# Adjacency build: low one-hots split between ScalarE and GpSimd in groups of four, products from all eight PSUM banks staged to SBUF by ScalarE, window list moved into zT

A Trainium2 kernel in raw Bass, reviewed for correctness before it was run.

## The reference

~~~python
import numpy as np
import jax
import jax.numpy as jnp
def _softmax(x, axis=-1):
    return jax.nn.softmax(x, axis=axis)
def _gelu(x):
    return jax.nn.gelu(x, approximate=True)
def _silu(x):
    return jax.nn.silu(x)
def _sigmoid(x):
    return jax.nn.sigmoid(x)
def _layernorm(x, axis=-1, eps=1e-05):
    m = jnp.mean(x, axis=axis, keepdims=True)
    v = jnp.var(x, axis=axis, keepdims=True)
    return (x - m) / jnp.sqrt(v + eps)
def _scatter_add(tgt, idx, src, axis=0):
    return tgt.at[idx].add(src)
def _segment_sum(src, seg, n):
    return jax.ops.segment_sum(src, seg, n)
kernel_name = 'mk_gnn_resnorm_d4_gnn_r32_c13470'
def setup_inputs(seed: int=0):
    np.random.seed(seed)
    _w = jnp.asarray
    def _rec_inputs():
        import jax
        import jax.numpy as jnp
        _gk = jax.random.key(seed)
        x = -0.0003713 + 1 * jax.random.normal(jax.random.fold_in(_gk, 1), (3125, 128), jnp.float32)
        src = jax.random.randint(jax.random.fold_in(_gk, 2), (100000,), 0, 3125, jnp.int32)
        dst = jax.random.randint(jax.random.fold_in(_gk, 3), (100000,), 0, 3125, jnp.int32)
        _o = jnp.argsort(dst, stable=True)
        src = src[_o]
        dst = dst[_o]
        edge_type_8 = jax.random.randint(jax.random.fold_in(_gk, 13), (100000,), 0, 8, jnp.int32)
        return (x, src, dst, edge_type_8)
    x, src, dst, edge_type_8 = _rec_inputs()
    def _L0_gnn_setup():
        import jax, jax.numpy as jnp
        import numpy as np
        N = 3125
        E = 50000
        D = 128
        EPS = 1e-05
        def _layer_norm(h, g, b):
            mu = jnp.mean(h, axis=-1, keepdims=True)
            var = jnp.mean((h - mu) ** 2, axis=-1, keepdims=True)
            return (h - mu) * jax.lax.rsqrt(var + EPS) * g + b
        key = jax.random.key(seed)
        ks = jax.random.split(key, 6)
        x = jax.random.normal(ks[0], (N, D), dtype=jnp.float32)
        edge_row = jax.random.randint(ks[1], (E,), 0, N, dtype=jnp.int32)
        edge_col = jax.random.randint(ks[2], (E,), 0, N, dtype=jnp.int32)
        scale = 1.0 / np.sqrt(D)
        inp = {'x': x, 'edge_row': edge_row, 'edge_col': edge_col}
        for i, kk in zip((1, 2, 3), (ks[3], ks[4], ks[5])):
            inp[f'W{i}'] = jax.random.normal(kk, (D, D), dtype=jnp.float32) * scale
            inp[f'b{i}'] = jnp.zeros((D,), jnp.float32)
            inp[f'g{i}'] = jnp.ones((D,), jnp.float32)
            inp[f'beta{i}'] = jnp.zeros((D,), jnp.float32)
        return inp
    _L0_gnn_all = _L0_gnn_setup()
    _L0_gnn_in = {k: v for k, v in _L0_gnn_all.items() if k in ('W1', 'b1', 'g1', 'beta1', 'W2', 'b2', 'g2', 'beta2', 'W3', 'b3', 'g3', 'beta3')}
    del _L0_gnn_all
    def _L1_gnn_setup():
        import jax, jax.numpy as jnp
        import numpy as np
        N_NODES = 50000
        key = jax.random.key(seed)
        k1, k2, k3, k4 = jax.random.split(key, 4)
        x = jax.random.normal(k1, (N_NODES, 128), dtype=jnp.float32)
        edge_index = jax.random.randint(k2, (2, 25000), 0, N_NODES, dtype=jnp.int64)
        W = jax.random.normal(k3, (128, 128), dtype=jnp.float32) * (1.0 / np.sqrt(128))
        b = jax.random.normal(k4, (128,), dtype=jnp.float32) * 0.01
        return {'x': x, 'edge_index': edge_index, 'W': W, 'b': b}
    _L1_gnn_all = _L1_gnn_setup()
    _L1_gnn_in = {k: v for k, v in _L1_gnn_all.items() if k in ('W', 'b')}
    del _L1_gnn_all
    def _L2_gnn_setup():
        import jax, jax.numpy as jnp
        import numpy as np
        BN_EPS = 1e-05
        def _batchnorm(h, gamma, beta):
            mu = jnp.mean(h, axis=0)
            var = jnp.mean((h - mu) ** 2, axis=0)
            return (h - mu) * jax.lax.rsqrt(var + BN_EPS) * gamma + beta
        key = jax.random.key(seed)
        ks = jax.random.split(key, 8)
        N, E, D = (50000, 25000, 128)
        x = jax.random.normal(ks[0], (N, D), dtype=jnp.float32)
        edge_index = jax.random.randint(ks[1], (2, E), 0, N, dtype=jnp.int64)
        s1 = 1.0 / np.sqrt(D)
        W1 = jax.random.uniform(ks[2], (D, D), jnp.float32, -s1, s1)
        b1 = jax.random.uniform(ks[3], (D,), jnp.float32, -s1, s1)
        W2 = jax.random.uniform(ks[4], (D, D), jnp.float32, -s1, s1)
        b2 = jax.random.uniform(ks[5], (D,), jnp.float32, -s1, s1)
        g1 = jnp.ones((D,), jnp.float32)
        beta1 = jnp.zeros((D,), jnp.float32)
        g2 = jnp.ones((D,), jnp.float32)
        beta2 = jnp.zeros((D,), jnp.float32)
        eps = jnp.array([0.1], jnp.float32)
        return {'x': x, 'edge_index': edge_index, 'eps': eps, 'W1': W1, 'b1': b1, 'g1': g1, 'beta1': beta1, 'W2': W2, 'b2': b2, 'g2': g2, 'beta2': beta2}
    _L2_gnn_all = _L2_gnn_setup()
    _L2_gnn_in = {k: v for k, v in _L2_gnn_all.items() if k in ('eps', 'W1', 'b1', 'g1', 'beta1', 'W2', 'b2', 'g2', 'beta2')}
    del _L2_gnn_all
    def _L3_gnn_setup():
        import jax, jax.numpy as jnp
        import numpy as np
        NUM_RELS = 8
        def rgcn_layer(x, src, dst, etype, W, W_root, b, num_rels):
            N = x.shape[0]
            do = W.shape[-1]
            h = jnp.einsum('ni,rio->rno', x, W)
            msg = h[etype, src]
            seg = dst * num_rels + etype
            sums = jax.ops.segment_sum(msg, seg, num_segments=N * num_rels)
            cnt = jax.ops.segment_sum(jnp.ones(msg.shape[0], x.dtype), seg, num_segments=N * num_rels)
            mean = sums / jnp.maximum(cnt, 1.0)[:, None]
            agg = mean.reshape(N, num_rels, do).sum(axis=1)
            return agg + x @ W_root + b
        key = jax.random.key(seed)
        ks = jax.random.split(key, 10)
        N, E = (50000, 18750)
        di, dh, do, R = (128, 256, 128, NUM_RELS)
        x = jax.random.normal(ks[0], (N, di), dtype=jnp.float32)
        edge_index = jax.random.randint(ks[1], (2, E), 0, N, dtype=jnp.int64)
        edge_type = jax.random.randint(ks[2], (E,), 0, R, dtype=jnp.int64)
        s1 = 1.0 / np.sqrt(di)
        s2 = 1.0 / np.sqrt(dh)
        W1 = jax.random.normal(ks[3], (R, di, dh), dtype=jnp.float32) * s1
        root1 = jax.random.normal(ks[4], (di, dh), dtype=jnp.float32) * s1
        b1 = jnp.zeros((dh,), jnp.float32)
        W2 = jax.random.normal(ks[5], (R, dh, do), dtype=jnp.float32) * s2
        root2 = jax.random.normal(ks[6], (dh, do), dtype=jnp.float32) * s2
        b2 = jnp.zeros((do,), jnp.float32)
        return {'x': x, 'edge_index': edge_index, 'edge_type': edge_type, 'W1': W1, 'root1': root1, 'b1': b1, 'W2': W2, 'root2': root2, 'b2': b2}
    _L3_gnn_all = _L3_gnn_setup()
    _L3_gnn_in = {k: v for k, v in _L3_gnn_all.items() if k in ('W1', 'root1', 'b1', 'W2', 'root2', 'b2')}
    del _L3_gnn_all
    return {'x': x, 'src': src, 'dst': dst, 'edge_type_8': edge_type_8, 'L0_gnn_W1': _L0_gnn_in['W1'], 'L0_gnn_b1': _L0_gnn_in['b1'], 'L0_gnn_g1': _L0_gnn_in['g1'], 'L0_gnn_beta1': _L0_gnn_in['beta1'], 'L0_gnn_W2': _L0_gnn_in['W2'], 'L0_gnn_b2': _L0_gnn_in['b2'], 'L0_gnn_g2': _L0_gnn_in['g2'], 'L0_gnn_beta2': _L0_gnn_in['beta2'], 'L0_gnn_W3': _L0_gnn_in['W3'], 'L0_gnn_b3': _L0_gnn_in['b3'], 'L0_gnn_g3': _L0_gnn_in['g3'], 'L0_gnn_beta3': _L0_gnn_in['beta3'], 'L1_gnn_W': _L1_gnn_in['W'], 'L1_gnn_b': _L1_gnn_in['b'], 'L2_gnn_eps': _L2_gnn_in['eps'], 'L2_gnn_W1': _L2_gnn_in['W1'], 'L2_gnn_b1': _L2_gnn_in['b1'], 'L2_gnn_g1': _L2_gnn_in['g1'], 'L2_gnn_beta1': _L2_gnn_in['beta1'], 'L2_gnn_W2': _L2_gnn_in['W2'], 'L2_gnn_b2': _L2_gnn_in['b2'], 'L2_gnn_g2': _L2_gnn_in['g2'], 'L2_gnn_beta2': _L2_gnn_in['beta2'], 'L3_gnn_W1': _L3_gnn_in['W1'], 'L3_gnn_root1': _L3_gnn_in['root1'], 'L3_gnn_b1': _L3_gnn_in['b1'], 'L3_gnn_W2': _L3_gnn_in['W2'], 'L3_gnn_root2': _L3_gnn_in['root2'], 'L3_gnn_b2': _L3_gnn_in['b2']}
def reference(x, src, dst, edge_type_8, L0_gnn_W1, L0_gnn_b1, L0_gnn_g1, L0_gnn_beta1, L0_gnn_W2, L0_gnn_b2, L0_gnn_g2, L0_gnn_beta2, L0_gnn_W3, L0_gnn_b3, L0_gnn_g3, L0_gnn_beta3, L1_gnn_W, L1_gnn_b, L2_gnn_eps, L2_gnn_W1, L2_gnn_b1, L2_gnn_g1, L2_gnn_beta1, L2_gnn_W2, L2_gnn_b2, L2_gnn_g2, L2_gnn_beta2, L3_gnn_W1, L3_gnn_root1, L3_gnn_b1, L3_gnn_W2, L3_gnn_root2, L3_gnn_b2):
    import jax
    import jax.numpy as jnp
    def _L0_gnn_ref(x, W1, b1, g1, beta1, W2, b2, g2, beta2, W3, b3, g3, beta3, edge_row, edge_col):
        import jax, jax.numpy as jnp
        import numpy as np
        N = 3125
        E = 50000
        D = 128
        EPS = 1e-05
        def _layer_norm(h, g, b):
            mu = jnp.mean(h, axis=-1, keepdims=True)
            var = jnp.mean((h - mu) ** 2, axis=-1, keepdims=True)
            return (h - mu) * jax.lax.rsqrt(var + EPS) * g + b
        n = x.shape[0]
        loops = jnp.arange(n, dtype=edge_row.dtype)
        row = jnp.concatenate([edge_row, loops])
        col = jnp.concatenate([edge_col, loops])
        deg = jax.ops.segment_sum(jnp.ones(row.shape[0], dtype=x.dtype), row, num_segments=n)
        dinv = jnp.where(deg > 0, jax.lax.rsqrt(deg), 0.0)
        w = dinv[row] * dinv[col]
        def gcn_layer(h, W, b, g, beta):
            h = h @ W
            msg = w[:, None] * h[col]
            h = jax.ops.segment_sum(msg, row, num_segments=n) + b
            return jax.nn.relu(_layer_norm(h, g, beta))
        h = gcn_layer(x, W1, b1, g1, beta1)
        h = gcn_layer(h, W2, b2, g2, beta2)
        h = gcn_layer(h, W3, b3, g3, beta3)
        return h
    def _L1_gnn_ref(x, edge_index, W, b):
        import jax, jax.numpy as jnp
        import numpy as np
        N_NODES = 50000
        n = x.shape[0]
        loops = jnp.arange(n, dtype=edge_index.dtype)
        src = jnp.concatenate([edge_index[0], loops])
        dst = jnp.concatenate([edge_index[1], loops])
        h = x @ W.T + b
        msgs = h[src]
        out = jax.ops.segment_sum(msgs, dst, num_segments=n)
        return out
    def _L2_gnn_ref(x, edge_index, eps, W1, b1, g1, beta1, W2, b2, g2, beta2):
        import jax, jax.numpy as jnp
        import numpy as np
        BN_EPS = 1e-05
        def _batchnorm(h, gamma, beta):
            mu = jnp.mean(h, axis=0)
            var = jnp.mean((h - mu) ** 2, axis=0)
            return (h - mu) * jax.lax.rsqrt(var + BN_EPS) * gamma + beta
        src, dst = (edge_index[0], edge_index[1])
        N = x.shape[0]
        aggr = jax.ops.segment_sum(x[src], dst, num_segments=N)
        out = (1.0 + eps) * x + aggr
        h = jax.nn.relu(_batchnorm(out @ W1 + b1, g1, beta1))
        h = jax.nn.relu(_batchnorm(h @ W2 + b2, g2, beta2))
        return h
    def _L3_gnn_ref(x, edge_index, edge_type, W1, root1, b1, W2, root2, b2):
        import jax, jax.numpy as jnp
        import numpy as np
        NUM_RELS = 8
        def rgcn_layer(x, src, dst, etype, W, W_root, b, num_rels):
            N = x.shape[0]
            do = W.shape[-1]
            h = jnp.einsum('ni,rio->rno', x, W)
            msg = h[etype, src]
            seg = dst * num_rels + etype
            sums = jax.ops.segment_sum(msg, seg, num_segments=N * num_rels)
            cnt = jax.ops.segment_sum(jnp.ones(msg.shape[0], x.dtype), seg, num_segments=N * num_rels)
            mean = sums / jnp.maximum(cnt, 1.0)[:, None]
            agg = mean.reshape(N, num_rels, do).sum(axis=1)
            return agg + x @ W_root + b
        src, dst = (edge_index[0], edge_index[1])
        h = rgcn_layer(x, src, dst, edge_type, W1, root1, b1, NUM_RELS)
        h = jax.nn.relu(h)
        return rgcn_layer(h, src, dst, edge_type, W2, root2, b2, NUM_RELS)
    edge_index = jnp.stack([src, dst])
    x = _layernorm(x + _L0_gnn_ref(x, L0_gnn_W1, L0_gnn_b1, L0_gnn_g1, L0_gnn_beta1, L0_gnn_W2, L0_gnn_b2, L0_gnn_g2, L0_gnn_beta2, L0_gnn_W3, L0_gnn_b3, L0_gnn_g3, L0_gnn_beta3, src, dst), axis=-1)
    x = _layernorm(x + _L1_gnn_ref(x, edge_index, L1_gnn_W, L1_gnn_b), axis=-1)
    x = _layernorm(x + _L2_gnn_ref(x, edge_index, L2_gnn_eps, L2_gnn_W1, L2_gnn_b1, L2_gnn_g1, L2_gnn_beta1, L2_gnn_W2, L2_gnn_b2, L2_gnn_g2, L2_gnn_beta2), axis=-1)
    x = _layernorm(x + _L3_gnn_ref(x, edge_index, edge_type_8, L3_gnn_W1, L3_gnn_root1, L3_gnn_b1, L3_gnn_W2, L3_gnn_root2, L3_gnn_b2), axis=-1)
    return x
_drawn_inputs = setup_inputs
def setup_inputs(seed=0):
    import zlib
    import numpy as np
    out = dict(_drawn_inputs(seed))
    spreads = {'L0_gnn_b1': (0.0, 0.1),
     'L0_gnn_g1': (1.0, 0.2),
     'L0_gnn_beta1': (0.0, 0.1),
     'L0_gnn_b2': (0.0, 0.1),
     'L0_gnn_g2': (1.0, 0.2),
     'L0_gnn_beta2': (0.0, 0.1),
     'L0_gnn_b3': (0.0, 0.1),
     'L0_gnn_g3': (1.0, 0.2),
     'L0_gnn_beta3': (0.0, 0.1),
     'L2_gnn_g1': (1.0, 0.2),
     'L2_gnn_beta1': (0.0, 0.1),
     'L2_gnn_g2': (1.0, 0.2),
     'L2_gnn_beta2': (0.0, 0.1),
     'L3_gnn_b1': (0.0, 0.1),
     'L3_gnn_b2': (0.0, 0.515)}
    factors = {'L1_gnn_b': 3.083, 'L2_gnn_b1': 8.0, 'L2_gnn_b2': 8.0}
    for name, (base, spread) in spreads.items():
        noise = np.random.default_rng([zlib.crc32(name.encode()), seed]).standard_normal(out[name].shape)
        drawn = base * np.exp(spread * noise) if base else spread * noise
        out[name] = jnp.asarray(drawn.astype(out[name].dtype))
    for name, factor in factors.items():
        out[name] = (out[name] * factor).astype(out[name].dtype)
    return out
~~~

## The kernel before

This version passed the check below.

Parts that the change does not touch are left out, as marked.

~~~python
from contextlib import ExitStack
import concourse.bass as bass
from concourse import mybir
ALU = mybir.AluOpType
ACT = mybir.ActivationFunctionType
AX = mybir.AxisListType
F32 = mybir.dt.float32
F16 = mybir.dt.float16
I32 = mybir.dt.int32
U32 = mybir.dt.uint32
P = 128
EPS = 1e-5
REL = 8
ROW_LOG2 = 7
WA = 8
WA_LOG2 = 3
GA = 2
WR = 64
WR_LOG2 = 6
REGS = 32
AHEAD = 4
class Lane:
    def __init__(self, sem):
        self.sem, self.count, self.program, self.seen = sem, 0, [], {}
    def wait(self, *tokens):
        for token in tokens:
            if token is None:
                continue
            sem, value = token
            if self.seen.get(id(sem), 0) < value:
                self.seen[id(sem)] = value
                self.program.append(lambda e, s=sem, v=value: e.wait_ge(s, v))
    def do(self, emit, *tokens):
        self.wait(*tokens)
        self.count += 1
        self.program.append(lambda e, f=emit, s=self.sem: f(e).then_inc(s, 1))
        return (self.sem, self.count)
    def quiet(self, emit, *tokens):
        self.wait(*tokens)
        self.program.append(lambda e, f=emit: f(e))
    def dma(self, out, in_, channel, *tokens, **how):
        self.wait(*tokens)
        channel[1] += 16
        self.program.append(lambda e, s=channel[0]: e.dma_start(out, in_, **how).then_inc(s, 16))
        return (channel[0], channel[1])
    def last(self):
        return (self.sem, self.count) if self.count else None
    def replay(self, e):
        for step in self.program:
            step(e)
def gnn_stack(nc, io, out):
    N, D = io["x"].shape
    E = io["src"].shape[0]
    NB = -(-N // P)
    NP = NB * P
    FULL = N // P
    TAILN = N - FULL * P
    T = -(-E // P)
    TB = -(-T // P)
    TFULL = (E // P) // P
    TROWS = E // P - TFULL * P
    TREST = E - (E // P) * P
    TLAST = T - TFULL * P
    JA = T + -(-N // WA) - 1
    JR = T + -(-N // WR) - 1
    H = io["L3_gnn_W1"].shape[2]
    HB = H // P
    CH = 512
    NCH = -(-NP // CH)
    chunk = [(c * CH, min(CH, NP - c * CH)) for c in range(NCH)]
    G = WR * REL // P
    GN = P // REL
    NW4 = NB * P // WR
    WPB = P // WR
    FX = 1024.0
    ctx = ExitStack()
    with ctx:
        def sem(name):
            return ctx.enter_context(nc.semaphore(name))
        def channel(name):
            return [sem(name), 0]
        def sb(name, shape, dt, where=None):
            return (where or ctx).enter_context(nc.sbuf_tensor(name, shape, dt))
        pe, dve, act, pool, sp = (Lane(sem(f"s_{n}")) for n in ("pe", "dve", "act", "pool", "sp"))
        pair = [ctx.enter_context(nc.psum_tensor(f"banks{i}", [P, 2 * CH], F32)) for i in range(4)]
        bank = [pair[i // 2][:, i % 2 * CH:(i % 2 + 1) * CH] for i in range(8)]
        ident = sb("ident", [P, P], F32)
        ident16 = sb("ident16", [P, P], F16)
        ones16 = sb("ones16", [P, 1], F16)
        ones_row = sb("ones_row", [1, P], F32)
        xres = sb("xres", [P, NB, D], F32)
        zT = sb("zT", [P, NP], F32)
        znode = zT[:, :].rearrange("p (b d) -> p b d", d=D)
        stats = sb("stats", [P, NB, 6], F32)
        mv = sb("mv", [P, NB, 2], F32)
        rstd = sb("rstd", [P, NB], F32)
        root = sb("root", [P, 2, NB], F32)
        nmr = sb("nmr", [P, NB], F32)
        small = sb("small", [P, 16], F32)
        smalli = sb("smalli", [P, 2], I32)
        rows = sb("rows", [P, 12, D], F32)
        colp = sb("colp", [P, 16], F32)
        scr_w = nc.dram_tensor("scr_windows", [1, JR], I32, kind="Internal").ap()
        scr_i = nc.dram_tensor("scr_index", [P, 2, JR], I32, kind="Internal").ap()
        scr_c = nc.dram_tensor("scr_code", [P, JR], F32, kind="Internal").ap()
        table1 = nc.dram_tensor("table1", [NP, 2 * D], F16, kind="Internal").ap()
        table2 = nc.dram_tensor("table2", [NP * REL, 2 * D], F16, kind="Internal").ap()
        m0 = pool.do(lambda e: e.memset(ident[:, :], 0.0))
        m1 = pool.do(lambda e: e.affine_select(out=ident[:, :], in_=ident[:, :], compare_op=ALU.not_equal,
                                               fill=1.0, base=0, pattern=[[-1, P]], channel_multiplier=1), m0)
        t_ident = pool.do(lambda e: e.tensor_copy(ident16[:, :], ident[:, :]), m1)
        pool.do(lambda e: e.memset(ones_row[:, :], 1.0))
        t_const = pool.do(lambda e: e.memset(ones16[:, :], 1.0))
        ch_x, ch_p = channel("ch_x"), channel("ch_param")
        m2 = dve.do(lambda e: e.memset(xres[:, FULL, :], 0.0))
        ROW = {}
        for k, name in enumerate(["L0_gnn_b1", "L0_gnn_g1", "L0_gnn_beta1", "L0_gnn_b2", "L0_gnn_g2",
                                  "L0_gnn_beta2", "L0_gnn_b3", "L0_gnn_g3", "L0_gnn_beta3", "L1_gnn_b",
                                  "L3_gnn_b2"]):
            ROW[name] = rows[:, k, :]
            act.dma(rows[:, k, :], io[name].rearrange("(a d) -> a d", a=1).broadcast_to([P, D]), ch_p)
        COL = {}
        for k, name in enumerate(["L2_gnn_b1", "L2_gnn_g1", "L2_gnn_beta1", "L2_gnn_b2", "L2_gnn_g2",
                                  "L2_gnn_beta2"]):
            COL[name] = colp[:, k:k + 1]
            act.dma(colp[:, k:k + 1], io[name].rearrange("(d a) -> d a", a=1), ch_p)
        for h in range(HB):
            act.dma(colp[:, 8 + h:9 + h], io["L3_gnn_b1"][h * P:h * P + P].rearrange("(d a) -> d a", a=1), ch_p)
        t_param = act.dma(colp[:, 10:11], io["L2_gnn_eps"].rearrange("(a d) -> a d", a=1).broadcast_to([P, 1]), ch_p)
        adj_ctx = ExitStack()
        adj = sb("adj", [P, NB, NP], F16, adj_ctx)
        own = ExitStack()
        flat = adj[:, :, :].rearrange("p b n -> p (b n)").bitcast(F32)
        carved = [0]
        def carve(shape, dt=F32):
            n = 1
            for k in shape[1:]:
                n *= k
            v = flat[0:shape[0], carved[0]:carved[0] + n]
            carved[0] += n
            shape = list(shape)
            if dt == F16:
                shape[-1] *= 2
            if dt != F32:
                v = v.bitcast(dt)
            if len(shape) == 3:
                v = v.rearrange("p (a b) -> p a b", b=shape[2])
            if len(shape) == 4:
                v = v.rearrange("p (a b c) -> p a b c", b=shape[2], c=shape[3])
            assert carved[0] <= NB * NP // 2
            return v
        nlo = zT[:, 0:JA]
        code = zT[:, JA:2 * JA]
        wcol = sb("wcol", [1, JA], I32, own)
        tab_i = carve([P, 3, TB, P], I32)
        prev_i = carve([P, TB], I32)
        steps = carve([P, JA])
        steps16 = carve([P, JA // 2], F16)
        ends = carve([P, 4, TB])
        tcol = carve([P, TB])
        tmp_i = carve([P, TB], I32)
        v_i = carve([P, 2, TB, P], I32)
        S_LO, S_HI, TYPE, D_LO, D_HI, TILE = 0, 1, 2, (3, 5), (4, 6), 7
        piece = carve([P, 8, TB, P // 2], F16)
        pick = carve([P, 4, CH // 2], F16)
        exp_f = carve([P, 6, CH])
        out_i = carve([P, 2, CH], I32)
        out_c = carve([P, CH])
        wrow_i = carve([1, CH], I32)
        free_end = NB * NP // 2
        t_zero_rest = pool.do(lambda e: e.memset(flat[:, carved[0]:free_end], 0.0))
        q0 = dve.do(lambda e: e.memset(tab_i[:, :, TFULL, :], 0))
        q1 = dve.do(lambda e: e.memset(tab_i[:, 1, TFULL, :], NP + 4095), q0)
        q2 = dve.do(lambda e: e.memset(prev_i[:, :], 0))
        ch_t = [channel(f"ch_tab{i}") for i in range(3)]
        t_tab = []
        for i, name in enumerate(["src", "dst", "edge_type_8"]):
            e1 = io[name]
            n0 = TFULL * P * P
            sp.dma(tab_i[:, i, 0:TFULL, :], e1[0:n0].rearrange("(b q e) -> q b e", q=P, e=P), ch_t[i])
            sp.dma(tab_i[0:TROWS, i, TFULL, :], e1[n0:n0 + TROWS * P].rearrange("(q e) -> q e", e=P), ch_t[i], q1)
            t_tab.append(sp.dma(tab_i[TROWS:TROWS + 1, i, TFULL, 0:TREST],
                                e1[n0 + TROWS * P:E].rearrange("(q e) -> q e", q=1), ch_t[i]))
        sp.dma(xres[:, 0:FULL, :], io["x"][0:FULL * P, :].rearrange("(b p) d -> p b d", p=P), ch_x)
        t_x = sp.dma(xres[0:TAILN, FULL, :], io["x"][FULL * P:N, :], ch_x, m2)
        ch_v = channel("ch_prev")
        dst2 = io["dst"][0:(E // P) * P].rearrange("(t e) -> t e", e=P)[:, P - 1:P]
        act.dma(prev_i[1:P, 0:1], dst2[0:P - 1, :], ch_v, q2, allow_slow_non_contiguous=True)
        for b in range(1, TB):
            n = min(P, T - b * P)
            t_prev = act.dma(prev_i[0:n, b:b + 1], dst2[b * P - 1:b * P - 1 + n, :], ch_v,
                             allow_slow_non_contiguous=True)
        i0 = pool.do(lambda e: e.iota(steps[:, :], pattern=[[1, JA]], base=0, channel_multiplier=0,
                                      allow_small_or_imprecise_dtypes=True))
        i1 = pool.do(lambda e: e.iota(tcol[:, :], pattern=[[P, TB]], base=0, channel_multiplier=1,
                                      allow_small_or_imprecise_dtypes=True))
        i2 = dve.do(lambda e: e.tensor_copy(steps16[:, :], steps[:, :]), i0)
        c0 = dve.last()
# ... lines 199 to 202 left out
        def low_high(v, lo, hi):
            a = dve.do(lambda e: e.tensor_scalar(v_i[:, 1, :, :], v, P - 1, None, ALU.bitwise_and), dve.last())
            dve.do(lambda e: e.tensor_copy(piece[:, lo, :, :], v_i[:, 1, :, :]), a)
            return dve.do(lambda e: e.tensor_tensor(piece[:, hi, :, :], v, v_i[:, 1, :, :], ALU.subtract), a)
        low_high(tab_i[:, 0, :, :], S_LO, S_HI)
        for k, lg in ((0, WA_LOG2), (1, WR_LOG2)):
# ... lines 209 to 213 left out
            a = dve.do(lambda e, k=k: e.scalar_tensor_tensor(out=ends[:, 2 * k + 1, :], in0=tmp_i[:, :], scalar=-1.0,
                                                             in1=tcol[:, :], op0=ALU.add, op1=ALU.add), a)
            a = dve.do(lambda e, k=k, W=(WA, WR)[k]: e.scalar_tensor_tensor(
                out=v_i[:, 0, :, :], in0=tile3, scalar=float(W), in1=tab_i[:, 1, :, :], op0=ALU.mult, op1=ALU.add), a)
            low_high(v_i[:, 0, :, :], D_LO[k], D_HI[k])
        t_ends = dve.do(lambda e: e.memset(ends[0:1, 1:4:2, 0:1], -1.0), dve.last())
# ... lines 220 to 225 left out
        for k, J in ((1, JR), (0, JA)):
            for a0 in range(0, J, CH):
                n = min(CH, J - a0)
                W = (WA, WR)[k]
                if k == 0:
                    sums_of = {0: [S_LO], 1: [S_HI], 2: [D_LO[0], D_HI[0]], 3: [TILE]}
                else:
                    sums_of = {0: [S_LO, S_HI], 1: [TYPE], 2: [D_LO[1], D_HI[1]], 3: [TILE]}
                for b in range(TB):
                    rws = P if b < TFULL else TLAST
                    s = npick % 2
                    u = dve.do(lambda e, s=s, k=k, b=b, a0=a0, n=n: e.tensor_scalar(
                        pick[:, 2 * s, 0:n], steps16[:, a0:a0 + n], ends[:, 2 * k, b:b + 1], None, ALU.is_le),
                        t_ends, i2, pick_free[s])
                    v = dve.do(lambda e, s=s, k=k, b=b, a0=a0, n=n: e.scalar_tensor_tensor(
                        out=pick[:, 2 * s + 1, 0:n], in0=steps16[:, a0:a0 + n], scalar=ends[:, 2 * k + 1, b:b + 1],
                        in1=pick[:, 2 * s, 0:n], op0=ALU.is_gt, op1=ALU.mult), u)
                    pe.wait(v, psum_free)
                    for i, kinds in sums_of.items():
                        for q in kinds:
                            f = lambda e, i=i, q=q, s=s, n=n, b=b, r=rws, kinds=kinds: e.matmul(
                                bank[i][:, 0:n], piece[0:r, q, b, :], pick[0:r, 2 * s + 1, 0:n],
                                start=(b == 0 and q == kinds[0]), stop=(b == TB - 1 and q == kinds[-1]))
                            if q == TILE:
                                w = pe.do(f)
                            else:
                                pe.quiet(f)
                    pick_free[s] = w
                    npick += 1
                st = steps[:, a0:a0 + n]
                PLACE, GE, IN, WIN, X, Y = (exp_f[:, i, 0:n] for i in range(6))
                dve.wait(w, dve.last())
                p_ = dve.do(lambda e, PLACE=PLACE, st=st, W=W, n=n: e.scalar_tensor_tensor(
                    out=PLACE, in0=st, scalar=-float(W), in1=bank[2][:, 0:n], op0=ALU.mult, op1=ALU.add))
                w_ = dve.do(lambda e, WIN=WIN, st=st, n=n: e.scalar_tensor_tensor(
                    out=WIN, in0=bank[3][:, 0:n], scalar=-1.0, in1=st, op0=ALU.mult, op1=ALU.add))
                g_ = dve.do(lambda e, GE=GE, PLACE=PLACE: e.tensor_scalar(GE, PLACE, 0.0, None, ALU.is_ge), p_)
                in_ = dve.do(lambda e, IN=IN, PLACE=PLACE, GE=GE, W=W: e.scalar_tensor_tensor(
                    out=IN, in0=PLACE, scalar=float(W), in1=GE, op0=ALU.is_lt, op1=ALU.mult), g_)
                if k == 0:
                    dve.do(lambda e, n=n, a0=a0: e.tensor_scalar(nlo[:, a0:a0 + n], bank[0][:, 0:n], -1.0, None, ALU.mult))
                    x_ = dve.do(lambda e, n=n, X=X, PLACE=PLACE: e.scalar_tensor_tensor(
                        out=X, in0=bank[1][:, 0:n], scalar=float(WA * GA) / P, in1=PLACE, op0=ALU.mult, op1=ALU.add), in_)
                    psum_free = x_
                    two = WIN.rearrange("p (a b) -> p a b", b=GA)
                    y_ = dve.do(lambda e, Y=Y, two=two, n=n: e.tensor_tensor(
                        Y.rearrange("p (a b) -> p a b", b=GA), two, two[:, :, 0:1].broadcast_to([P, n // GA, GA]),
                        ALU.subtract), w_)
                    x_ = dve.do(lambda e, X=X, Y=Y: e.scalar_tensor_tensor(out=X, in0=Y, scalar=float(WA), in1=X,
                                                                           op0=ALU.mult, op1=ALU.add), y_, x_)
                    x_ = dve.do(lambda e, X=X, Y=Y, IN=IN: e.scalar_tensor_tensor(
                        out=Y, in0=X, scalar=1.0, in1=IN, op0=ALU.add, op1=ALU.mult), x_)
                    dve.do(lambda e, Y=Y, a0=a0, n=n: e.tensor_scalar(code[:, a0:a0 + n], Y, -1.0, None, ALU.add), x_)
                    dve.do(lambda e, WIN=WIN, a0=a0, n=n: e.tensor_scalar(wcol[:, a0:a0 + n], WIN[0:1, :], float(WA),
                                                                          None, ALU.mult))
                else:
                    dve.do(lambda e, n=n: e.tensor_copy(out_i[:, 0, 0:n], bank[0][:, 0:n]), store_free)
                    y_ = dve.do(lambda e, n=n, Y=Y: e.tensor_copy(Y, bank[1][:, 0:n]))
                    x_ = dve.do(lambda e, n=n, X=X, PLACE=PLACE: e.scalar_tensor_tensor(
                        out=X, in0=PLACE, scalar=float(REL), in1=bank[1][:, 0:n], op0=ALU.mult, op1=ALU.add), in_)
                    psum_free = dve.do(lambda e, n=n, Y=Y: e.scalar_tensor_tensor(
                        out=out_i[:, 1, 0:n], in0=bank[0][:, 0:n], scalar=float(REL), in1=Y, op0=ALU.mult,
                        op1=ALU.add), y_)
                    x_ = dve.do(lambda e, X=X, GE=GE, IN=IN: e.scalar_tensor_tensor(
                        out=GE, in0=X, scalar=1.0, in1=IN, op0=ALU.add, op1=ALU.mult), x_)
                    dve.do(lambda e, GE=GE, n=n: e.tensor_scalar(out_c[:, 0:n], GE, -1.0, None, ALU.add), x_)
                    g = dve.do(lambda e, WIN=WIN, n=n: e.tensor_copy(wrow_i[:, 0:n], WIN[0:1, :]))
                    sp.dma(scr_i[:, :, a0:a0 + n], out_i[:, :, 0:n], ch_s, g)
                    sp.dma(scr_c[:, a0:a0 + n], out_c[:, 0:n], ch_s)
                    store_free = sp.dma(scr_w[:, a0:a0 + n], wrow_i[:, 0:n], ch_s)
        t_plan = dve.last()
        cut = carved[0] * 2 // 3
        t_zero = [pool.do(lambda e: e.memset(flat[:, cut:carved[0]], 0.0), t_plan, store_free),
                  dve.do(lambda e: e.memset(flat[:, 0:cut], 0.0), t_plan, store_free, pe.last()), t_zero_rest]
        NL = 8
        NC = NB * WA * GA
        assert JA % GA == 0
        iota = sb("iota", [P, NC], F16, own)
        dist = sb("dist", [P, 4, P], F16, own)
        lo_hot = sb("lo_hot", [P, NL, P], F16, own)
        hi_hot = sb("hi_hot", [P, NL, NC], F16, own)
        t_iota = pool.do(lambda e: e.iota(iota[:, :], pattern=[[1, NC]], base=0, channel_multiplier=0,
                                          allow_small_or_imprecise_dtypes=True), t_plan, store_free)
        regs = {}
        mm_tok, lo_tok, hi_tok, add_tok, dist_tok = [], [], [], [], []
        def distance(j):
            if j < JA:
                dist_tok.append(act.do(lambda e: e.activation(dist[:, j % 4, :], iota[:, 0:P], ACT.Abs,
                                                              bias=nlo[:, j:j + 1], scale=1.0),
                                       t_iota, t_plan, lo_tok[j - 4] if j >= 4 else None))
        def hots(j):
            s = j % NL
            free = mm_tok[j - NL] if j >= NL else None
            lo_tok.append(act.do(lambda e: e.activation(lo_hot[:, s, :], dist[:, j % 4, :], ACT.Relu, bias=1.0,
                                                        scale=-1.0), dist_tok[j], free))
            distance(j + 2)
            hi_tok.append(dve.do(lambda e: e.tensor_scalar(hi_hot[:, s, :], iota[:, :], code[:, j:j + 1], None,
                                                           ALU.is_equal), t_iota, t_plan, free))
        distance(0)
        distance(1)
        for j in range(AHEAD):
            hots(j)
        for j in range(0, JA, GA):
            k = j // GA
            for q in range(GA):
                s = (j + q) % NL
                mm = pe.do(lambda e, s=s, k=k, q=q: e.matmul(bank[4 + k % 4][:, 0:NC], lo_hot[:, s, :], hi_hot[:, s, :],
                                                             start=(q == 0), stop=(q == GA - 1)),
                           lo_tok[j + q], hi_tok[j + q], add_tok[k - 4] if k >= 4 else None)
                mm_tok.append(mm)
            if j % (GA * REGS) == 0:
                n = min(REGS, (JA - j) // GA)
                def load(e, j=j, n=n):
                    if not regs:
                        regs["dve"] = [e.alloc_register(f"window{i}") for i in range(REGS)]
                    e.load(regs["dve"][0:n], wcol[0:1, j:j + GA * (n - 1) + 1:GA])
                dve.quiet(load)
            def add(e, k=k):
                c = e.snap(regs["dve"][k % REGS], min_val=0, max_val=NP - WA * GA)
                a = adj[:, :, bass.ds(c, WA * GA)]
                return e.tensor_tensor(a, a, bank[4 + k % 4][:, 0:NC].rearrange("p (h w) -> p h w", w=WA * GA), ALU.add)
            add_tok.append(dve.do(add, mm, add_tok[k - 1] if k else None, *t_zero))
            for q in range(GA):
                if j + q + AHEAD < JA:
                    hots(j + q + AHEAD)
        own.close()
        for b in range(NB):
            t_self = dve.do(lambda e, b=b: e.tensor_tensor(adj[:, b, b * P:b * P + P], adj[:, b, b * P:b * P + P],
                                                           ident16[:, :], ALU.add), add_tok[-1], t_ident)
        adj_ready = t_self
        dense = ExitStack()
        split = sb("split", [P, NB, 2, D], F16, dense)
        hT = split[:, :, :, :].rearrange("p b s d -> p (b s d)").bitcast(F32)
        weights = sb("weights", [P, 7, D], F32, dense)
        deg = sb("deg", [P, NB], F32, dense)
        dinv = sb("dinv", [P, NB], F32, dense)
        ch_w = channel("ch_weights")
        WT = {}
        for k, name in enumerate(["L0_gnn_W1", "L0_gnn_W2", "L0_gnn_W3", "L1_gnn_W", "L2_gnn_W1", "L2_gnn_W2"]):
            WT[name] = weights[:, k, :]
            t_w = sp.dma(weights[:, k, :], io[name], ch_w, t_self)
        def turn(ready, solo=0):
            token = ready
            k = 0
            freed = [None] * 8
            ends_ = []
            pairs = []
            for i in range(NB):
                pairs.append((i, i, 1))
                for j0 in range(i + 1, NB, 8):
                    pairs.append((i, j0, min(8, NB - j0)))
            for i, j0, n in pairs:
                pa, pb = (2 * k) % 8, (2 * k + 1) % 8
                k += 1
                va = bank[pa][:, :].bitcast(F16)
                vb = bank[pb][:, :].bitcast(F16)
                pe.wait(token, t_ident, freed[pa], freed[pb])
                for m in range(n):
                    j = j0 + m
                    f = lambda e, m=m, j=j, i=i, va=va: e.transpose(va[:, m * P:m * P + P], adj[:, i, j * P:j * P + P], ident16[:, :])
                    if m == n - 1:
                        w1 = pe.do(f)
                    else:
                        pe.quiet(f)
                w2 = w1
                if j0 != i:
                    for m in range(n):
                        j = j0 + m
                        f = lambda e, m=m, j=j, i=i, vb=vb: e.transpose(vb[:, m * P:m * P + P], adj[:, j, i * P:i * P + P], ident16[:, :])
                        if m == n - 1:
                            w2 = pe.do(f)
                        else:
                            pe.quiet(f)
                freed[pa] = act.do(lambda e, i=i, j0=j0, n=n, va=va: e.activation(
                    adj[:, j0:j0 + n, i * P:i * P + P], va[:, 0:n * P].rearrange("p (n q) -> p n q", q=P), ACT.Copy), w2)
                ends_.append(freed[pa])
                if j0 != i:
                    if k <= solo:
                        freed[pb] = act.do(lambda e, i=i, j0=j0, n=n, vb=vb: e.activation(
                            adj[:, i, j0 * P:(j0 + n) * P], vb[:, 0:n * P], ACT.Copy), w2)
                    else:
                        freed[pb] = dve.do(lambda e, i=i, j0=j0, n=n, vb=vb: e.tensor_copy(
                            adj[:, i, j0 * P:(j0 + n) * P], vb[:, 0:n * P]), w2)
                    ends_.append(freed[pb])
            return [act.last(), dve.last()]
        def degrees(ready, to):
            pe.wait(*ready, t_const)
            for b in range(NB):
                for k in range(NB):
                    f = lambda e, b=b, k=k: e.matmul(bank[7][:, b:b + 1], adj[:, k, b * P:b * P + P], ones16[:, :],
                                                     start=(k == 0), stop=(k == NB - 1))
                    if b == NB - 1 and k == NB - 1:
                        w = pe.do(f)
                    else:
                        pe.quiet(f)
            return dve.do(lambda e: e.tensor_copy(to[:, :], bank[7][:, 0:NB]), w)
        def aggregate(ready, block_ready, unscale, eps_rhs=None):
            pe.wait(*ready)
            for k in range(NB):
                pe.wait(*block_ready[k])
                for s in range(2):
                    for c, (c0, n) in enumerate(chunk):
                        last = k == NB - 1 and s == 1
                        f = lambda e, k=k, s=s, c=c, c0=c0, n=n, last=last: e.matmul(
                            bank[c][:, 0:n], split[:, k, s, :], adj[:, k, c0:c0 + n],
                            start=(k == 0 and s == 0), stop=last)
                        if last and c == NCH - 1:
                            w = pe.do(f)
                        else:
                            pe.quiet(f)
                    if eps_rhs is not None and k == NB - 1 and s == 0:
                        for b in range(NB):
                            pe.quiet(lambda e, b=b: e.matmul(
                                bank[b * P // CH][:, b * P % CH:b * P % CH + P], xres[:, b, :], eps_rhs,
                                start=False, stop=False, skip_group_check=True))
            toks = []
            for c, (c0, n) in enumerate(chunk):
                if c % 2:
                    toks.append(dve.do(lambda e, c=c, c0=c0, n=n: e.tensor_scalar(zT[:, c0:c0 + n], bank[c][:, 0:n],
                                                                                 unscale, None, ALU.mult), w))
                else:
                    toks.append(act.do(lambda e, c=c, c0=c0, n=n: e.activation(zT[:, c0:c0 + n], bank[c][:, 0:n],
                                                                               ACT.Copy if isinstance(unscale, float) else ACT.Identity,
                                                                               scale=unscale), w))
            return toks
        def project(ready, W, fold):
            pe.wait(*ready)
            for i, quad in enumerate(quads):
                for b in quad:
                    w = pe.do(lambda e, b=b, i=i: e.matmul(bank[i][:, b % 4 * P:b % 4 * P + P], zT[:, b * P:b * P + P], W,
                                                           start=True, stop=True))
                folded = {b: fold(b, bank[i][:, b % 4 * P:b % 4 * P + P], w) for b in quad}
                t = stats_of(znode, quad, folded)
            return t
        def rsqrt(to, var, eps, ready):
            n = to.shape[1]
            v, r = root[:, 0, 0:n], root[:, 1, 0:n]
            a = dve.do(lambda e: e.tensor_scalar(v, var, eps, None, ALU.add), ready)
            a = act.do(lambda e: e.activation(r, v, ACT.Sqrt), a)
            a = dve.do(lambda e: e.reciprocal(to, r), a)
            a = dve.do(lambda e: e.tensor_tensor(r, to, to, ALU.mult), a)
            a = dve.do(lambda e: e.tensor_tensor(r, r, v, ALU.mult), a)
            a = dve.do(lambda e: e.tensor_scalar(r, r, -0.5, 1.5, ALU.mult, ALU.add), a)
            return dve.do(lambda e: e.tensor_tensor(to, to, r, ALU.mult), a)
        quads = [range(b, min(b + 4, NB)) for b in range(0, NB, 4)]
        def stats_of(src, quad, ready):
            for b in quad:
                a = dve.do(lambda e, b=b: e.bn_stats(stats[:, b, :], src[:, b, :]), ready[b])
            for b in quad:
                c = dve.do(lambda e, b=b: e.bn_aggr(mv[:, b, :], stats[:, b, :]), a)
            return c
        def norm_params(ready):
            d = rsqrt(rstd[:, :], mv[:, :, 1], EPS, ready)
            return dve.do(lambda e: e.scalar_tensor_tensor(out=nmr[:, :], in0=mv[:, :, 0], scalar=-1.0, in1=rstd[:, :],
                                                           op0=ALU.mult, op1=ALU.mult), d)
        def normalize(dst, src, quad, ready, both=True):
            last = {}
            for b in quad:
                if b % 2 and both:
                    last[1] = act.do(lambda e, b=b: e.activation(dst[:, b, :], src[:, b, :], ACT.Identity,
                                                                 bias=nmr[:, b:b + 1], scale=rstd[:, b:b + 1]), ready)
# ... lines 487 to 489 left out
            return list(last.values())
        def norm_all(dst, src, ready, both=True):
            for quad in quads:
                t = stats_of(src, quad, ready)
# ... lines 494 to 502 left out
        def percol(col):
            return col.unsqueeze(2).broadcast_to([P, col.shape[1], D])
        def split_parts(src, quad, scale, ready):
            q0, q1 = quad[0], quad[-1] + 1
            hi = act.do(lambda e: e.activation(split[:, q0:q1, 0, :], src[:, q0:q1, :],
# ... lines 508 to 539 left out
        for layer in (1, 2, 3):
            W, bias = WT[f"L0_gnn_W{layer}"], ROW[f"L0_gnn_b{layer}"]
            gain, beta = ROW[f"L0_gnn_g{layer}"], ROW[f"L0_gnn_beta{layer}"]
            z = aggregate(turned, block_ready, small[:, 2 * layer - 1:2 * layer])
            def fold(b, ps, w, bias=bias):
                return dve.do(lambda e: e.scalar_tensor_tensor(out=znode[:, b, :], in0=ps, scalar=dinv[:, b:b + 1],
                                                               in1=bias, op0=ALU.mult, op1=ALU.add), w)
# ... lines 547 to 564 left out
        l0_projected = p
        def next_stream(t, scale=FX):
            p = norm_params(t)
            ready, xr_ = {}, {}
# ... lines 569 to 579 left out
        tr = dve.do(lambda e: e.tensor_copy(weights[:, 6, :], bank[7][:, 0:P]), tr)
        def fold1(b, ps, w):
            a = dve.do(lambda e: e.scalar_tensor_tensor(out=znode[:, b, :], in0=ROW["L1_gnn_b"], scalar=deg[:, b:b + 1],
                                                        in1=ps, op0=ALU.mult, op1=ALU.add), w, t_cnt)
# ... lines 584 to 593 left out
        NG = 6
# ... lines 595 to 618 left out
        t_w3 = sp.dma(root2[:, :, :], io["L3_gnn_root2"].rearrange("(h k) o -> k h o", k=P), ch_l4)
        pool.wait(adj_free)
        z0 = pool.do(lambda e: e.memset(gath[:, :, :], 1.0))
        z0 = pool.do(lambda e: e.iota(iota_r[:, :], pattern=[[1, G * P]], base=0, channel_multiplier=0,
# ... lines 623 to 633 left out
        for layer in (1, 2):
            W = WT[f"L2_gnn_W{layer}"]
# ... lines 636 to 683 left out
        xT = sb("xT", [P, 2, P], F32, rel)
        def two_parts(hi, lo, src, scale, ready):
            a = act.do(lambda e: e.activation(hi, src, ACT.Identity, scale=scale), *ready)
            return dve.do(lambda e: e.scalar_tensor_tensor(out=lo, in0=src, scalar=scale, in1=hi, op0=ALU.mult,
# ... lines 688 to 690 left out
        def relation_sums(table, which, unscale, ready, between=()):
            between = list(between)
            NPAIR = 3
            gt, ht, mt, at = [], [], [], []
            pool.wait(*ready, t_lists, z0)
            dve.wait(*sums_zero, t_lists, z0)
            def gather(j):
                s = j % NG
                ch = ch_g[s]
                ch[1] += 16
                pool.wait(mt[j - NG] if j >= NG else None)
                pool.program.append(lambda e, s=s, j=j: e.indirect_dma_start(
                    gath[:, s, 0:2 * D], None, table,
# ... lines 704 to 711 left out
            for j in range(JR):
                s = j % NG
                gather(j)
                pe.wait(gt[j], ht[j], at[j - NPAIR] if j >= NPAIR else None)
                ps = pair[j % NPAIR]
                for g in range(G):
# ... lines 718 to 726 left out
                if j % REGS == 0:
                    n = min(REGS, JR - j)
                    def load(e, j=j, n=n):
                        dregs["r"] = regs["dve"]
                        e.load(dregs["r"][0:n], win[0:1, j:j + n])
                    dve.quiet(load)
                def add(e, j=j, ps=ps):
                    c = e.snap(dregs["r"][j % REGS], min_val=0, max_val=NW4 - 1)
                    a = sums[:, bass.ds(c, 1), :, :].rearrange("p o g d -> p (o g) d")
# ... lines 736 to 749 left out
        GB = WPB * G
        sums_g = sums[:, :, :, :].rearrange("p w g d -> p (w g) d")
        ones_all = sb("ones_all", [P, P], F32, rel)
        t_ones = pool.do(lambda e: e.memset(ones_all[:, :], 1.0), t_table1)
        act.wait(t_w3, *x_ready)
        sq1, sq2 = zT[:, 0:(REL + 1) * H], relT[:, :, :, :].rearrange("p s r n -> p (s r n)")
        act.do(lambda e: e.activation(sq1[:, 0:REL * H], w1.rearrange("p r o -> p (r o)"), ACT.Square), dve.last(), t_table1)
# ... lines 757 to 922 left out
_INS = ['x', 'src', 'dst', 'edge_type_8'] + [f"L0_gnn_{p}{i}" for i in (1, 2, 3) for p in ("W", "b", "g", "beta")] + \
# ... lines 924 to 926 left out
def kernel(**inputs):
# ... lines 928 to 933 left out
    for name in _INS:
        a = _np.ascontiguousarray(inputs[name])
        arrays[f"in_{name}_dram"] = a
        io[name] = nc.dram_tensor(f"in_{name}_dram", a.shape, _mybir.dt.from_np(a.dtype), kind="ExternalInput").ap()
    x = arrays["in_x_dram"]
    out = nc.dram_tensor("out_0_dram", x.shape, _mybir.dt.from_np(x.dtype), kind="ExternalOutput").ap()
# ... lines 940 to 943 left out
~~~

## The change

The change rebalances the loop that builds the dense adjacency matrix from one-hot products. Low one-hots are made four steps at a time, alternate groups by ScalarE (Abs then Relu) and by GpSimd (`is_equal` against a negative iota). ScalarE evacuates each product from one of eight PSUM banks into a fp16 `stage` ring, so that the VectorE add into `adj` reads only SBUF and runs one pair behind. The window offsets are stored one per pair in unused columns of `zT`, which makes room in SBUF for the new rings.

~~~diff
--- before.py
+++ after.py
@@ -17,8 +17,9 @@
 GA = 2
 WR = 64
 WR_LOG2 = 6
 REGS = 32
+POOL_EVERY = 2
 AHEAD = 4
 class Lane:
     def __init__(self, sem):
         self.sem, self.count, self.program, self.seen = sem, 0, [], {}
@@ -150,9 +151,9 @@
             assert carved[0] <= NB * NP // 2
             return v
         nlo = zT[:, 0:JA]
         code = zT[:, JA:2 * JA]
-        wcol = sb("wcol", [1, JA], I32, own)
+        wcol = zT[0:1, 2 * JA:2 * JA + JA // GA].bitcast(I32)
         tab_i = carve([P, 3, TB, P], I32)
         prev_i = carve([P, TB], I32)
         steps = carve([P, JA])
         steps16 = carve([P, JA // 2], F16)
@@ -275,10 +276,10 @@
                                                                            op0=ALU.mult, op1=ALU.add), y_, x_)
                     x_ = dve.do(lambda e, X=X, Y=Y, IN=IN: e.scalar_tensor_tensor(
                         out=Y, in0=X, scalar=1.0, in1=IN, op0=ALU.add, op1=ALU.mult), x_)
                     dve.do(lambda e, Y=Y, a0=a0, n=n: e.tensor_scalar(code[:, a0:a0 + n], Y, -1.0, None, ALU.add), x_)
-                    dve.do(lambda e, WIN=WIN, a0=a0, n=n: e.tensor_scalar(wcol[:, a0:a0 + n], WIN[0:1, :], float(WA),
-                                                                          None, ALU.mult))
+                    dve.do(lambda e, WIN=WIN, a0=a0, n=n: e.tensor_scalar(
+                        wcol[:, a0 // GA:(a0 + n) // GA], WIN[0:1, 0:n:GA], float(WA), None, ALU.mult))
                 else:
                     dve.do(lambda e, n=n: e.tensor_copy(out_i[:, 0, 0:n], bank[0][:, 0:n]), store_free)
                     y_ = dve.do(lambda e, n=n, Y=Y: e.tensor_copy(Y, bank[1][:, 0:n]))
                     x_ = dve.do(lambda e, n=n, X=X, PLACE=PLACE: e.scalar_tensor_tensor(
@@ -296,59 +297,107 @@
         t_plan = dve.last()
         cut = carved[0] * 2 // 3
         t_zero = [pool.do(lambda e: e.memset(flat[:, cut:carved[0]], 0.0), t_plan, store_free),
                   dve.do(lambda e: e.memset(flat[:, 0:cut], 0.0), t_plan, store_free, pe.last()), t_zero_rest]
-        NL = 8
+        LG = 4
+        NLO, NHI, NST = 4, 8, 4
+        AHEAD_LO = 2
         NC = NB * WA * GA
-        assert JA % GA == 0
+        NG_LO = JA // LG
+        assert JA % LG == 0 and LG % GA == 0
         iota = sb("iota", [P, NC], F16, own)
-        dist = sb("dist", [P, 4, P], F16, own)
-        lo_hot = sb("lo_hot", [P, NL, P], F16, own)
-        hi_hot = sb("hi_hot", [P, NL, NC], F16, own)
+        minus_iota = sb("minus_iota", [P, P], F16, own)
+        dist = sb("dist", [P, 2, LG * P], F16, own)
+        lo_hot = sb("lo_hot", [P, NLO, LG, P], F16, own)
+        hi_hot = sb("hi_hot", [P, NHI, NC], F16, own)
+        stage = sb("stage", [P, NST, NC], F16, own)
         t_iota = pool.do(lambda e: e.iota(iota[:, :], pattern=[[1, NC]], base=0, channel_multiplier=0,
                                           allow_small_or_imprecise_dtypes=True), t_plan, store_free)
+        t_minus = pool.do(lambda e: e.iota(minus_iota[:, :], pattern=[[-1, P]], base=0, channel_multiplier=0,
+                                           allow_small_or_imprecise_dtypes=True))
+        AHEAD_HI = 6
+        adds = []
         regs = {}
-        mm_tok, lo_tok, hi_tok, add_tok, dist_tok = [], [], [], [], []
-        def distance(j):
-            if j < JA:
-                dist_tok.append(act.do(lambda e: e.activation(dist[:, j % 4, :], iota[:, 0:P], ACT.Abs,
-                                                              bias=nlo[:, j:j + 1], scale=1.0),
-                                       t_iota, t_plan, lo_tok[j - 4] if j >= 4 else None))
-        def hots(j):
-            s = j % NL
-            free = mm_tok[j - NL] if j >= NL else None
-            lo_tok.append(act.do(lambda e: e.activation(lo_hot[:, s, :], dist[:, j % 4, :], ACT.Relu, bias=1.0,
-                                                        scale=-1.0), dist_tok[j], free))
-            distance(j + 2)
+        mm_tok, hi_tok, add_tok, stage_tok = [], [], [], []
+        lo_tok, dist_tok, relu_tok = {}, {}, {}
+        def by_act(g):
+            return g % POOL_EVERY != POOL_EVERY - 1
+        act_groups = [g for g in range(NG_LO) if by_act(g)]
+        turn_of = {g: i for i, g in enumerate(act_groups)}
+        def distances(g, k):
+            i = turn_of[g]
+            j = g * LG + k
+            dist_tok[g] = act.do(lambda e: e.activation(dist[:, i % 2, k * P:(k + 1) * P], iota[:, 0:P], ACT.Abs,
+                                                        bias=nlo[:, j:j + 1], scale=1.0),
+                                 t_iota, t_plan, relu_tok.get(act_groups[i - 2]) if i >= 2 else None)
+        def low_hots(g):
+            free = mm_tok[(g - NLO + 1) * LG - 1] if g >= NLO else None
+            if by_act(g):
+                lo_tok[g] = relu_tok[g] = act.do(lambda e: e.activation(
+                    lo_hot[:, g % NLO, :, :].rearrange("p k i -> p (k i)"), dist[:, turn_of[g] % 2, :], ACT.Relu,
+                    bias=1.0, scale=-1.0), dist_tok[g], free)
+            else:
+                for k in range(LG):
+                    j = g * LG + k
+                    lo_tok[g] = pool.do(lambda e, j=j, k=k: e.tensor_scalar(
+                        lo_hot[:, g % NLO, k, :], minus_iota[:, :], nlo[:, j:j + 1], None, ALU.is_equal),
+                        *((t_minus, t_plan, free) if k == 0 else ()))
+        def high_hot(j):
+            s = j % NHI
             hi_tok.append(dve.do(lambda e: e.tensor_scalar(hi_hot[:, s, :], iota[:, :], code[:, j:j + 1], None,
-                                                           ALU.is_equal), t_iota, t_plan, free))
-        distance(0)
-        distance(1)
-        for j in range(AHEAD):
-            hots(j)
+                                                           ALU.is_equal),
+                                 t_iota, t_plan, mm_tok[j - NHI] if j >= NHI else None))
+        def next_act(g):
+            return next((h for h in range(g + 1, NG_LO) if by_act(h)), None)
+        started = -1
+        for g in range(AHEAD_LO):
+            if by_act(g):
+                for k in range(LG):
+                    distances(g, k)
+                started = g
+            low_hots(g)
+        h = next_act(started)
+        for k in range(LG):
+            distances(h, k)
+        due = []
+        PER_PAIR = 1
+        for j in range(AHEAD_HI):
+            high_hot(j)
         for j in range(0, JA, GA):
             k = j // GA
+            g = j // LG
+            ps = bank[k % 8][:, 0:NC]
             for q in range(GA):
-                s = (j + q) % NL
-                mm = pe.do(lambda e, s=s, k=k, q=q: e.matmul(bank[4 + k % 4][:, 0:NC], lo_hot[:, s, :], hi_hot[:, s, :],
-                                                             start=(q == 0), stop=(q == GA - 1)),
-                           lo_tok[j + q], hi_tok[j + q], add_tok[k - 4] if k >= 4 else None)
+                mm = pe.do(lambda e, j=j + q, ps=ps, q=q: e.matmul(
+                    ps, lo_hot[:, j // LG % NLO, j % LG, :], hi_hot[:, j % NHI, :], start=(q == 0), stop=(q == GA - 1)),
+                    lo_tok[g], hi_tok[j + q], stage_tok[k - 8] if k >= 8 else None)
                 mm_tok.append(mm)
-            if j % (GA * REGS) == 0:
-                n = min(REGS, (JA - j) // GA)
-                def load(e, j=j, n=n):
+            stage_tok.append(act.do(lambda e, k=k, ps=ps: e.activation(stage[:, k % NST, :], ps, ACT.Copy),
+                                    mm, add_tok[k - NST] if k >= NST else None))
+            if j % LG == 0 and g + AHEAD_LO < NG_LO:
+                low_hots(g + AHEAD_LO)
+                if by_act(g + AHEAD_LO) and next_act(g + AHEAD_LO) is not None:
+                    due += [(next_act(g + AHEAD_LO), m) for m in range(LG)]
+            for item in due[:PER_PAIR]:
+                distances(*item)
+            due = due[PER_PAIR:]
+            if k % REGS == 1:
+                n = min(REGS, JA // GA - k + 1)
+                def load(e, k=k, n=n):
                     if not regs:
                         regs["dve"] = [e.alloc_register(f"window{i}") for i in range(REGS)]
-                    e.load(regs["dve"][0:n], wcol[0:1, j:j + GA * (n - 1) + 1:GA])
+                    e.load(regs["dve"][0:n], wcol[0:1, k - 1:k - 1 + n])
                 dve.quiet(load)
             def add(e, k=k):
                 c = e.snap(regs["dve"][k % REGS], min_val=0, max_val=NP - WA * GA)
                 a = adj[:, :, bass.ds(c, WA * GA)]
-                return e.tensor_tensor(a, a, bank[4 + k % 4][:, 0:NC].rearrange("p (h w) -> p h w", w=WA * GA), ALU.add)
-            add_tok.append(dve.do(add, mm, add_tok[k - 1] if k else None, *t_zero))
+                return e.tensor_tensor(a, a, stage[:, k % NST, :].rearrange("p (h w) -> p h w", w=WA * GA), ALU.add)
             for q in range(GA):
-                if j + q + AHEAD < JA:
-                    hots(j + q + AHEAD)
+                if j + q + AHEAD_HI < JA:
+                    high_hot(j + q + AHEAD_HI)
+            adds.append(add)
+            for i in range(max(k - 1, 0), k if j + GA < JA else k + 1):
+                add_tok.append(dve.do(adds[i], stage_tok[i], add_tok[i - 1] if i else None, *t_zero))
         own.close()
         for b in range(NB):
             t_self = dve.do(lambda e, b=b: e.tensor_tensor(adj[:, b, b * P:b * P + P], adj[:, b, b * P:b * P + P],
                                                            ident16[:, :], ALU.add), add_tok[-1], t_ident)
~~~

## The check

The check is the build for the chip, then a run in the instruction-level simulator with its race detector on. The run must end, and the outputs must be finite and agree with the reference within bounds. The ways it can end:

A. it passes
B. a data race: two accesses to the same memory (SBUF, PSUM or DRAM) that nothing orders, a PSUM bank conflict among them
C. a semaphore race: a wait that different increments can meet, or an increment or clear that is not ordered with a wait and can change what the wait sees
D. deadlock or hang: instructions wait on each other for ever, whether the build finds the cycle, the simulator stops, or the run times out
E. NaN or inf turns up in an output or on the way
F. wrong values: finite, but they differ from the reference by more than the check allows
G. a read of memory that was never written or still holds another tile's data, or an access out of bounds
H. the build refuses the kernel: no space, an operand or instruction that the hardware rules do not allow, or a check of the builder such as low-precision accumulation
I. the chip stops the program with an error

## The review, before the run

Sizes: NB=25, NP=3200, T=782, JA=1172, NC=400, NG_LO=293 and 586 pairs. `assert JA % LG == 0` holds because 1172 = 4·293.

**Window registers.** These carry the most index arithmetic.
- The add now trails by one pair, so the load moved to `k % REGS == 1` and reads `wcol[0:1, k - 1:k - 1 + n]`. At k=1 it loads windows 0..31. Add 31 is emitted at k=32. At k=33 windows 32..63 are loaded before add 32.
- The last load is at k=577 with n = min(32, 586-577+1) = 10, covering windows 576..585. The last trip emits adds 584 and 585, which use registers 8 and 9. Safe.
- Chunks of 512, 512 and 148 are even, so `WIN[0:1, 0:n:GA]` matches `wcol[:, a0 // GA:(a0 + n) // GA]`. The values equal those the old strided load picked.

**wcol in zT.** It takes columns 2344..2929 of 3200, clear of `nlo` and `code`. The `wcol` writes precede `t_plan`, and the VectorE queue waits on `t_plan` in its own zeroing memset, before any load. The first visible overwrites of `zT` come in `aggregate`, after the adds that consume the loads.

**lo_hot.** There are four slots of four steps. The wait `mm_tok[(g - NLO + 1) * LG - 1]` is the last matmul of group g-4, and it is already emitted when `low_hots(g + 2)` is called. GpSimd waits only at k=0, which suffices on one in-order queue. PE waits for the last of the four through `lo_tok[g]`.

**dist.** There are two slots, indexed by ScalarE turn.
- One distance per pair gives four per two groups. Group 4's four come at j=0, 2, 4, 6, and its Relu is emitted at j=8.
- `relu_tok.get(act_groups[i - 2])` never falls through to None: group 4 finds 0 and group 6 finds 2. Group 292 is complete before `low_hots(292)` at g=290.

**hi_hot.** There are eight slots, six ahead. `high_hot(j+6)` and `high_hot(j+7)` wait on `mm_tok[j-2]` and `mm_tok[j-1]`, both present.

**PSUM.**
- PE writes `bank[k % 8]` after `stage_tok[k - 8]`, and ScalarE reads it after `mm`.
- Banks 0..3 were read by VectorE in planning. The first matmuls wait on `hi_tok`, which follows those reads and `t_plan` on VectorE.
- `turn` and `degrees` come after `adj_ready`, which follows every stage copy through the adds.

**stage.** ScalarE writes slot k%4 after `add_tok[k - NST]`. At trip k, adds 0..k-2 exist, so k-4 is present. Each add waits on `stage_tok[i]`, its predecessor and `t_zero`.

**Deadlock and counts.** Every wait names a token created earlier in the Python order, and each lane replays in that order. That order is therefore a valid schedule and no cycle can form. Each compute lane counts only its own increments.

**Reuse after own.close().** The weights DMA waits on `t_self`. That orders after the last add, hence the stage copies, the matmuls and both one-hot producers.

**Numerics.** `minus_iota` equals `nlo` exactly where i = lo, and -0.0 equals 0 in a numeric compare. Padding steps have code -1 and so an empty high one-hot. Staged counts are small integers, exact in fp16. The layout still matches the `(h w)` split.

**Initialisation.** `dist`, `lo_hot`, `hi_hot`, `stage` and `minus_iota` are each fully written before being read.

**Space, the least trusted place.** The own buffers take 800+256+2048+4096+6400+3200 = 16800 bytes per partition. The visible persistent tensors take about 34.5 KB and `adj` takes 160000, giving about 211,330. The Trainium skill's SBUF page leaves about 208 KiB (212,992) after the descriptor scratch, so roughly 1.6 KB remains. Keeping the old `wcol` would have overflowed. The later dense phase already needs about 211,170, so this level was nearly reached before.

**Engine legality.** GpSimd touches only SBUF. Its `tensor_scalar` with an fp32 pointer and `is_equal`, and the negative-step iota, look like ordinary forms. They are the only instruction forms here that the visible earlier code does not show.

Chances: A 89%, B 3%, C 0.5%, D 1%, E 0.5%, F 2%, G 1%, H 2.5%, I 0.5%.

Forecast: A

## The result

The version passed the check.

## Which parts matter

Each of these was run through the same check:

- the change without its part at lines 154 to 154 (from `wcol = sb("wcol", [1, JA], I32, own)`) of the kernel before: was refused by the build ("AssertionError: ran out of SBUF while allocating tensor stage (dt.float16[128, 4, 400]); need 3200B, have 0B (base=229344, top=229344) /   line 989, in kernel: gnn_stack(nc, io, out) /   line 312, in gnn_stack: stage = sb("stage", [P, NST, NC], F16, own)")

## Why

The check passed, so the build accepted the version, the race detector reported nothing and the outputs agreed. Only one part was tested by leaving it out. The other reasons below are read from the code.

**Space.** With `wcol = sb("wcol", [1, JA], I32, own)` put back, the build refused `stage`: "need 3200B, have 0B (base=229344, top=229344)". The old `wcol` occupies one partition, yet its 1172·4 = 4688 bytes are unavailable on every partition. The new line `wcol = zT[0:1, 2 * JA:2 * JA + JA // GA].bitcast(I32)` costs nothing, because columns 2344 to 2929 of `zT` lie past `nlo` and `code`.

The visible tensors, rounded up to 32 bytes, come to about 211,328 bytes. The later dense phase already needed about 211,168 and was accepted. If the reported 0 B is the true free space, removing 4688 bytes and adding 3200 leaves about 1.5 KB.

**Window list.** The `wcol` write is the last VectorE instruction in the `k == 0` branch, and that pass runs second. `t_plan = dve.last()` therefore names the final `wcol` write. VectorE waits on it before `e.memset(flat[:, 0:cut], 0.0)`, ahead of every register load.

**Registers.** `if k % REGS == 1` belongs with the add that trails by one pair. Trip 32 emits add 31, and trip 33 loads windows 32 to 63 before it emits add 32. Keeping the load at multiples of 32 would have replaced register 31 just before add 31 used it, which would send counts to the wrong columns (not run). The last load, at k=577, takes 10 windows. Add 585 uses register 9.

**PSUM and stage.** A matmul into `bank[k % 8]` waits on `stage_tok[k - 8] if k >= 8 else None`. The ScalarE copy waits on `mm` and on `add_tok[k - NST] if k >= NST else None`. At trip k, adds 0 to k-2 already exist, so k-4 is available. Banks 0 to 3, which planning used, are covered at first reuse by `hi_tok`, which follows the planning reads on VectorE.

**Low one-hots.** Slot `g % NLO` is freed by `mm_tok[(g - NLO + 1) * LG - 1]`, the last matmul of group g-4. GpSimd waits only for k=0 and PE waits on the fourth write, which suffices on one in-order queue whose four writes raise one semaphore.

**Distances.** This schedule has no slack. Every second group belongs to ScalarE, so four distances fall due every four pairs and `PER_PAIR = 1` emits exactly four. Group 4's are emitted at j=0, 2, 4 and 6, and its Relu at j=8. `POOL_EVERY = 3` would make eight due in six pairs. A Relu could then be emitted before all its distances, with `dist_tok` naming only part of them (not run).

`relu_tok.get(...)` would return None silently if the older Relu had not been emitted. Group 4 finds group 0's Relu and group 6 finds group 2's, so the guard is always real here.

**Numerics.** `minus_iota` equals `nlo` only at i = lo, so `is_equal` gives the same 0/1 row as Abs then Relu. The staged products are small integer counts, exact in fp16.

**Not settled.** No run varies a ring depth, `POOL_EVERY` or the load trip. Against the 212,992 bytes that the review took as the limit, the visible tally, rounded up to 32 bytes, predicts about 160 bytes left before `stage` in the refused build, while the tool says 0. The difference may be unseen tensors or the allocator's rounding. The callers of `turn` and `degrees` are in lines left out.

## On a chip

The pass says nothing of speed: each add into `adj` now has two SBUF inputs while GpSimd reads SBUF for its one-hots, and by the Trainium skill's page "SBUF — State Buffer" that pair contends for a shared read interface, the later instruction blocking until the earlier ends. That page describes lost time, not wrong data, and no timing is shown. Whether the split of work pays on a chip rests on nothing shown.

## The review in hindsight

The forecast was right. The step that closed the main doubt was the byte count with its comparison: "The later dense phase already needs about 211,170, so this level was nearly reached before." That put the new peak only some 160 bytes above one the build had accepted.

"Keeping the old `wcol` would have overflowed" was confirmed: `stage`, the last allocation, was refused, though the review had not named the tensor. The register trip count, the zero-slack distance schedule and the ring waits were each closed with numbers and agree with the pass.

One small flaw is that the margin was given as "roughly 1.6 KB remains" without a reserve for unseen or rounded bytes. The refused build reports 0 B where the rounded tally leaves about 160, so the margin may be nearer 1.5 KB. The two new GpSimd forms were left as "look like ordinary forms", and the build has since accepted them.

## What to carry to other kernels

When a change adds rings near the SBUF limit, add up the bytes per partition at each allocation peak and compare with a peak that the build already accepted. A one-partition tensor still uses its bytes on all partitions, so moving a small list into unused columns of a live tensor can decide whether the kernel builds. For such a move, check that the columns are clear of their neighbours, that the last write is ordered before the first read, and that the host tensor's next write to those columns is ordered after the last read.
